# A change to a kernel

A Trainium2 kernel in raw Bass. Each change is traced through the code before it is run; then its result is given, and at the end why.

## The inputs

From the reference program:

~~~python
kernel_name = 'mk_vit_tower_d1_tok_img4096_r4_4be77d'
~~~

The reference program's inputs, by name, type and shape:

~~~text
x: float32 [64, 64, 64, 2]
L0_tok_A_abslog: float32 [64, 64]
L0_tok_A_phase: float32 [64, 64]
L0_attn_Wqkv: float32 [1024, 1088]
L0_attn_Wo: float32 [1024, 1024]
L0_ffn_A_w: float32 [512, 1024]
L0_ffn_B_w: float32 [1024, 512]
L0_ffn_Wq_w: float32 [16, 1024]
L0_ffn_keys: float32 [64, 16]
~~~

## The kernel

This version passes the check below. Parts that the changes do not touch are left out, as marked.

~~~python
import math
from contextlib import ExitStack
import numpy as np
import concourse.bass as bass
from concourse import mybir
F32 = mybir.dt.float32
F16 = mybir.dt.float16
I32 = mybir.dt.int32
ALU = mybir.AluOpType
ACT = mybir.ActivationFunctionType
AX = mybir.AxisListType.X
RMAX = bass.bass_isa.ReduceOp.max
P = 128
BATCH, SEQ, HID = 64, 64, 1024
MODES = 64
HEADS, DH = 32, 32
NE, RANK, TOPK, RDIM = 64, 8, 16, 16
BOT = NE * RANK
KT = HID // P
ZT = BOT // P
WO_PARTS = 4
TILES = BATCH * SEQ // P
# ... lines 23 to 25 left out
HALF = 512
NQ, NA, NB = 4, 16, 16
TK = NA + NB + NQ
HC = 4
# ... lines 30 to 32 left out
ROUND_13 = 1536.0
TWO_PI_HI = 6.28125
TWO_PI_LO = 2 * math.pi - TWO_PI_HI
# ... lines 36 to 54 stand in the diff
    users = BANKS[BANK_OF[user]]
    at = [u for u, _ in users].index(user)
    if not isinstance(i, int):
        return (i - STEADY[0]) * len(users) + uses_before(user, STEADY[0])
    return (sum(has(part, j) for j in range(FIRST, i) for _, part in users)
            + sum(has(part, i) for _, part in users[:at]))
def wait(eng, sem, value):
    if isinstance(value, int) and value <= 0:
        return
# ... lines 64 to 74 stand in the diff
    with ctx:
        def sb(name, shape, dt=F32):
            return ctx.enter_context(nc.sbuf_tensor(name, shape, dt))
        def sem(name):
            return ctx.enter_context(nc.semaphore(name))
        h_dram = nc.dram_tensor("h_rows", [BATCH * SEQ, HID], F32, kind="Internal").ap()
        QKV = HID + 2 * DH
        wqkv_s = sb("wqkv_s", [P, 2, KT, QKV], F16)
        wa_s = sb("wa_s", [P, 2, KT, BOT], F16)
        wr_s = sb("wr_s", [P, 2, KT, NE], F16)
        wb_s = sb("wb_s", [P, 2, ZT, HID], F16)
        wo_s = sb("wo_s", [P, 2, KT, HID], F16)
        stage = sb("stage", [P, KT * QKV])
# ... lines 88 to 93 left out
        RW, QW, AW, OW, BW = range(5)
# ... lines 95 to 97 left out
        def take(cols, dt=F32, rows=P):
            at = top[0]
            n = cols if dt == F32 else (cols + 1) // 2
            top[0] += n
            assert top[0] <= ARENA, top[0]
            v = arena[0:rows, at:at + n]
            return v if dt == F32 else v.bitcast(dt)
# ... lines 105 to 113 left out
        RW_ = NA * NB
# ... lines 115 to 118 left out
        krow = [take(HC * HALF) for _ in range(2)]
        wq_s = krow[1][0:RDIM, 0:HID]
        top[0] = at_parts
        turn, turn_abs, etab = (take(SEQ * TK).rearrange("p (h k) -> p h k", k=TK) for _ in range(3))
# ... lines 123 to 146 stand in the diff
        rs = take(16).rearrange("p (l k) -> p l k", l=2)
        half_neg = take(1)
        r_sc, r_w1, r_w2, r_sel, r_exp, r_gate = (take(NE) for _ in range(6))
        m8a, m8b = take(8), take(8)
        r_one = take(4)
        ps = ctx.enter_context(nc.psum_tensor("ps", [P, 8, HALF], F32))
        bank = {name: ps[:, n, :] for n, name in enumerate(BANKS)}
        full = {b: sem(f"{b}_full") for b in BANKS}
        free = {b: sem(f"{b}_free") for b in BANKS}
# ... lines 156 to 184 left out
        wo_hi, wo_lo = sem("wo_hi"), sem("wo_lo")
# ... lines 186 to 193 left out
        alibi_in = sem("alibi_in")
        h_loaded = sem("h_loaded")
        hres_loaded = sem("hres_loaded")
        out_stored = sem("out_stored")
        stats1, stats2 = sem("stats1"), sem("stats2")
        mv_ready = [sem("mean_var1"), sem("mean_var2")]
        rsd = [sem("rstd_steps1"), sem("rstd_steps2")]
# ... lines 201 to 213 stand in the diff
        PREPS = [(AW, g, 0) for g in range(KT)] + [(BW, g, part) for g in range(ZT) for part in range(HID // HALF)]
        def ffn_weight(w):
# ... lines 216 to 228 stand in the diff
            wait(eng, free[BANK_OF[user]], uses_before(user, i) + 1)
        def take_bank(eng, user, i):
            wait(eng, free[BANK_OF[user]], uses_before(user, i))
        def phase1_over(eng):
            eng.wait_ge(krow_ready, SEQ)
            for b in range(2):
                eng.wait_ge(k_stored[b], 64 * CHUNKS // 2)
        def apart(eng):
            eng.sem_inc(passed)
        block = ctx.enter_context(nc.Block())
        @block.sync
        def _(sp):
# ... lines 241 to 270 left out
            with sp.Fori(3, 3 + KT // 2) as j:
                for b in range(2):
# ... lines 273 to 276 left out
                    sp.dma_start(stage[:, bass.ds((n - 6) * HID, HID)],
                                 wo[bass.ds((n - 6) * P, P), :]).then_inc(wo_in, 16)
            for n in range(6 + KT, CHUNKS):
                store_k(n - 1, (n - 1) % 2)
            store_k(CHUNKS - 1, 1)
            phase1_over(sp)
# ... lines 283 to 302 stand in the diff
                    sp.dma_start_transpose(x1T.rearrange("p s k t -> p (s k) t"), x_rows).then_inc(x1_turned, 16)
# ... lines 304 to 319 stand in the diff
        def _(pe):
            eye = ident[:, :]
            pe.wait_ge(const_in, 16 * 5)
            for src, at in ((al_s, 0), (ph_s, 1)):
                for half in range(2):
                    mm = pe.matmul(ps[half * 64:half * 64 + 64, at, 0:SEQ], src, ident[0:SEQ, 0:SEQ],
# ... lines 326 to 369 left out
            def prepare(n):
                w, g, part = PREPS[n]
                src, _ = ffn_weight(w)
                if n in (0, KT):
                    pe.wait_ge(wscale, w + 1)
                if KT <= n < KT + 4:
                    take_bank(pe, f"s_{n % 4}", 1)
                wait(pe, prep_free, n - 3)
                for m in range(4):
                    mm = pe.transpose(bank[f"sc{n % 4}"][:, m * P:(m + 1) * P],
                                      src[:, 4 * part + m, g * P:(g + 1) * P], eye)
                mm.then_inc(prep_full, 1)
# ... lines 382 to 385 left out
            def product(dst, xt, w, ktiles, cols):
                return product_part(dst, xt, w, ktiles, cols, 0, ktiles)
            def product_part(dst, xt, w, ktiles, cols, k0, k1):
                for k in range(k0, k1):
                    for n, (s, ws) in enumerate(PASSES):
                        mm = pe.matmul(dst, xt[:, s, k, :], w[:, ws, k, cols],
                                       start=(k == 0 and n == 0), stop=(k == ktiles - 1 and n == 2))
# ... lines 393 to 405 stand in the diff
                    pe.wait_ge(blocks_zero, 1)
                preparing = isinstance(i, int) and i == 1
                if on("attn"):
# ... lines 409 to 432 stand in the diff
                    pe.wait_ge(prep_free, len(PREPS))
                if on("ffn"):
                    wait(pe, x2_turned, 16 * (i - 1))
                    take_bank(pe, "r", i)
                    fill("r", i, product(bank["small"][:, 0:NE], x2T, wr_s, KT, slice(0, NE)))
# ... lines 438 to 512 stand in the diff
            cp = ACT.Copy
            act.wait_ge(keys_T, 1)
            act.activation(keysT_s[:, :], ps[0:RDIM, 2, 0:NE], cp).then_inc(keys_Ts, 1)
            act.wait_ge(exponent_ready, 1)
            act.activation(etab, etab, ACT.Exp).then_inc(exp_done, 1)
# ... lines 518 to 551 left out
            def prepare(n):
                w, g, part = PREPS[n]
                act.wait_ge(prep_full, n + 1)
                act.activation(ffn_weight(w)[1][:, 0, g, part * HALF:(part + 1) * HALF], bank[f"sc{n % 4}"], cp,
                               scale=scales[:, w, 4:5]).then_inc(prep_hi, 1)
            def split_wo(m):
                n = KT // WO_PARTS
                act.activation(wo_s[:, 0, m * n:(m + 1) * n, :],
                               stage[:, m * n * HID:(m + 1) * n * HID].rearrange("p (k n) -> p k n", n=HID), cp,
                               scale=scales[:, OW, 4:5]).then_inc(wo_hi, 1)
            act.wait_ge(wscale, AW + 1)
# ... lines 563 to 577 stand in the diff
                    wait(act, x1_turned, 16 * (min(i + 1, TILES) if isinstance(i, int) else i + 1))
                    act.activation(x_rows[:, 0:HID], xn2, cp).then_inc(x2_hi, 1)
                if on("attn"):
                    filled(act, "kv", i)
# ... lines 582 to 590 stand in the diff
                        for n in range(4):
                            prepare(KT + n)
# ... lines 593 to 620 stand in the diff
                        wait(act, x2_turned, 16 * (i - 1))
                    elif on("attn"):
# ... lines 623 to 641 stand in the diff
            def link(ins, n):
                ins.then_inc(pool_steps, 1)
                pool.wait_ge(pool_steps, n)
# ... lines 645 to 680 left out
            with pool.Fori(1, CHUNKS // 2) as j:
                for b in range(2):
                    chunk(2 * j + b, b)
# ... lines 684 to 690 stand in the diff
                done, v, base = rsd[l], rs[:, l, :], 6 * (n)
                wait(pool, mv_ready[l], n + 1)
                apart(pool)
                pool.tensor_scalar(v[:, 0:1], mv[:, l, 1:2], EPS, None, ALU.add).then_inc(done, 1)
# ... lines 695 to 698 left out
                pool.wait_ge(done, base + 3)
                pool.tensor_tensor(v[:, 3:4], v[:, 2:3], v[:, 0:1], ALU.mult).then_inc(done, 1)
                pool.wait_ge(done, base + 4)
                apart(pool)
# ... lines 703 to 709 stand in the diff
                    scale_of_all(OW)
                if on("proj"):
                    rstd(1, i - 1)
                if isinstance(i, int) and i == 0:
                    scale_of_all(BW)
            steps(pool, step)
        @block.vector
        def _(dve):
            cnt = [0]
            def link(ins):
                cnt[0] += 1
                ins.then_inc(dve_steps, 1)
                dve.wait_ge(dve_steps, cnt[0])
# ... lines 723 to 843 left out
            def prepare(n):
                w, g, part = PREPS[n]
                cols, dst = slice(part * HALF, (part + 1) * HALF), ffn_weight(w)[1]
                dve.wait_ge(prep_hi, n + 1)
                dve.scalar_tensor_tensor(dst[:, 1, g, cols], bank[f"sc{n % 4}"], scales[:, w, 4:5],
                                         dst[:, 0, g, cols], ALU.mult, ALU.subtract).then_inc(prep_free, 1)
            for n in range(KT):
# ... lines 851 to 858 stand in the diff
            def norm_stats(l, src, n):
                for k in range(2):
                    dve.bn_stats(bn[:, l, 6 * k:6 * k + 6], src[:, k * HALF:(k + 1) * HALF]).then_inc(stats1, 1)
# ... lines 862 to 864 left out
            def normalise(l, src, dst, n, done):
                wait(dve, rsd[l], 6 * (n + 1))
                dve.tensor_scalar(dst, src, mv[:, l, 0:1], rs[:, l, 5:6], ALU.subtract, ALU.mult).then_inc(done, 1)
            def split_wo(m):
                n = KT // WO_PARTS
                cols = slice(m * n * HID, (m + 1) * n * HID)
                dve.wait_ge(wo_hi, m + 1)
                dve.scalar_tensor_tensor(wo_s[:, 1, m * n:(m + 1) * n, :].rearrange("p k n -> p (k n)"),
# ... lines 873 to 883 stand in the diff
                        ins = dve.tensor_tensor(k_blk[rows, 1, :, j, :],
# ... lines 885 to 900 stand in the diff
                    base = 8 * t
                    dve.tensor_scalar(r_sc, bank["small"][:, 0:NE], inv[RW], None, ALU.mult).then_inc(free["small"], 1)
                    emptied(dve, "r", i)
# ... lines 904 to 915 left out
                    dve.tensor_scalar(r_sel, r_w2, TAKEN, None, ALU.is_equal).then_inc(route, 1)
                    dve.tensor_scalar(r_exp, r_sc, m8a[:, 0:1], None, ALU.subtract).then_inc(route, 1)
                    wait(dve, route_exp, t + 1)
                    dve.scalar_tensor_tensor(r_gate, r_exp, 1.0, r_sel, ALU.mult, ALU.mult,
# ... lines 920 to 937 stand in the diff
                    dve.scalar_tensor_tensor(probs[:, cols], bank[f"sc{n}"], c_score, alibi[:, cols],
                                             ALU.mult, ALU.add).then_inc(free[f"sc{n}"], 1)
                p3 = probs.rearrange("p (h k) -> p h k", h=HEADS)
# ... lines 941 to 1015 stand in the diff
                    dve.tensor_tensor(scales[:, OW, 0:1], scales[:, OW, 1:2], scales[:, OW, 2:3],
# ... lines 1017 to 1025 stand in the diff
    return (base ** np.arange(1, n + 1, dtype=np.float64)).astype(np.float32)
def _constants():
    ident = np.eye(P, dtype=np.float32)
    pos = np.arange(SEQ)
    bias = _slopes(HEADS)[None, :, None] * (pos[None, None, :] - pos[:, None, None]).astype(np.float32)
    bias = np.where(pos[None, None, :] <= pos[:, None, None], bias, np.float32(-1e30)).astype(np.float32)
    alibi = np.concatenate([bias, bias]).reshape(P, HEADS * SEQ)
    powers = np.zeros((2, TK), np.float32)
    for cols, unit in ((A_COLS, NB), (Q_COLS, NA * NB), (B_COLS, 1)):
# ... lines 1035 to 1053 left out
~~~

## The check

Each version is built for the chip and then run in the instruction-level simulator with its race detector on. The run must end, and the outputs must be finite and agree with the reference within bounds. A version can fail by a data race, a semaphore race, a deadlock, NaN or inf, wrong values, a read of memory that it has not written, or a refusal by the build. The simulator fills memory that was never written with NaN and refuses most reads of bytes that still belong to an earlier tile. The race detector takes semaphore waits and drains, with what follows from them, as order. Queue order serves between TensorE's matmuls and transposes, except in the row-tile case below; on another engine it does not order a compute instruction's write after an earlier compute instruction's read, whatever the distance. It also counts as data races, when nothing orders them, two engines on one PSUM bank and 32-partition quadrant, reads included; two matmuls from different row tiles of one tiling mode into one bank and quadrant; and two Pool instructions in which different Q7 cores both read or both write the same 16 partitions, the cores being counted from each operand's start partition. A wait on an engine's compute instruction covers its earlier compute instructions. Most reads of SBUF or PSUM bytes last written under another tensor's name are refused, padding included.

## Change 1, to the kernel above

~~~diff
--- before.py
+++ after.py
@@ -36,19 +36,19 @@
 TURN = 6.283185
 TAKEN = -3.0e38
 FIRST, LAST = -1, TILES + 1
-STEADY = (3, TILES - 2)
+STEADY = (4, TILES - 2)
 def has(part, i):
     lo, hi = {"next": (-1, TILES - 2), "attn": (0, TILES - 1), "proj": (1, TILES), "ffn": (2, TILES + 1)}[part]
     return lo <= i <= hi
 BANKS = {
-    "turn": [("qT_0", "attn"), ("qT_1", "attn"), ("zT", "ffn")],
-    "wide0": [("q_0", "attn"), ("z", "ffn"), ("f_1", "ffn"), ("o_1", "proj")],
-    "wide1": [("q_1", "attn"), ("f_0", "ffn"), ("o_0", "proj")],
+    "wide0": [("z", "ffn"), ("f_0", "ffn")],
+    "wide1": [("q_0", "attn"), ("a_0", "proj"), ("o_0", "proj")],
+    "wide2": [("q_1", "attn"), ("a_1", "proj"), ("o_1", "proj")],
     "small": [("kv", "attn"), ("kT", "attn"), ("r", "ffn")],
-    "sc0": [("s_0", "attn"), ("p_0", "attn"), ("a_0", "attn")],
-    "sc1": [("s_1", "attn"), ("p_1", "attn"), ("a_1", "attn")],
-    "sc2": [("s_2", "attn"), ("p_2", "attn")],
-    "sc3": [("s_3", "attn"), ("p_3", "attn")],
+    "sc0": [("s_0", "attn")],
+    "sc1": [("s_1", "attn")],
+    "sc2": [("s_2", "attn")],
+    "sc3": [("s_3", "attn"), ("f_1", "ffn")],
 }
 BANK_OF = {user: bank for bank, users in BANKS.items() for user, _ in users}
 def uses_before(user, i):
@@ -64,11 +64,12 @@
     eng.wait_ge(sem, value)
 def steps(eng, body):
     for i in range(FIRST, STEADY[0]):
-        body(i, lambda part, i=i: has(part, i))
-    with eng.Fori(STEADY[0], STEADY[1]) as i:
-        body(i, lambda part: True)
+        body(i, i % 2, lambda part, i=i: has(part, i))
+    with eng.Fori(STEADY[0] // 2, STEADY[1] // 2) as j:
+        for odd in range(2):
+            body(2 * j + odd, odd, lambda part: True)
     for i in range(STEADY[1], LAST + 1):
-        body(i, lambda part, i=i: has(part, i))
+        body(i, i % 2, lambda part, i=i: has(part, i))
 def vit_layer(nc, x, abslog, phase, wqkv, wo, aw, bw, wq, keys,
               ident_c, alibi_c, times_c, out):
     ctx = ExitStack()
@@ -123,24 +124,25 @@
         top[0] = 0
         h_in = take(HID)
         h_res = take(HID)
-        h_mid = take(HID)
-        h_out = take(HID)
+        h_mid = [take(HID) for _ in range(2)]
         xn1, xn2 = h_in, take(HID)
+        x_rows = take(2 * HID, F16)
         x1T = take(2 * HID, F16).rearrange("p (s k t) -> p s k t", s=2, k=KT)
         x2T = take(2 * HID, F16).rearrange("p (s k t) -> p s k t", s=2, k=KT)
         attT = take(2 * HID, F16).rearrange("p (s k t) -> p s k t", s=2, k=KT)
+        qT = take(2 * HID, F16).rearrange("p (s g t) -> p s g t", s=2, g=KT)
+        z_rows = take(2 * BOT, F16)
         zT = take(2 * BOT, F16).rearrange("p (s k t) -> p s k t", s=2, k=ZT)
-        x_rows = take(2 * HID, F16)
-        q_then_p = take(HEADS * SEQ)
-        q_row = q_then_p[:, 0:HID]
-        qT = q_then_p[:, HID:2 * HID].bitcast(F16).rearrange("p (s g t) -> p s g t", s=2, g=KT)
-        pT = q_then_p.rearrange("p (u t) -> p u t", t=P)
+        HP = HEADS * SEQ // 2
+        p_rows = stage[:, 2 * HP * 2:2 * HP * 3].bitcast(F16).rearrange("t (p s w) -> t p s w", p=2, s=2)
+        pT = stage[:, 2 * HP * 3:2 * HP * 4].bitcast(F16).rearrange("w (p s u t) -> w p s u t", p=2, s=2, t=P)
         k_rep = take(4 * DH)
         k_blk = take(2 * 2 * 4 * SEQ, F16).rearrange("p (s b j k) -> p s b j k", s=2, b=2, j=4)
-        v_blk = take(2 * 2 * DH).rearrange("p (b m) -> p b m", b=2)
+        v_rows = take(2 * 2 * DH)
+        v_blk = [take(2 * 2 * 2 * DH, F16).rearrange("p (s w) -> p s w", s=2) for _ in range(2)]
         probs = take(HEADS * SEQ)
         alibi = take(HEADS * SEQ)
-        smax, ssum, srec = take(HEADS), take(HEADS), take(HEADS)
+        nmax, ssum, srec = take(HEADS), take(HEADS), take(HEADS)
         zg = take(BOT)
         bn = take(24).rearrange("p (l k) -> p l k", l=2)
         mv = take(4).rearrange("p (l k) -> p l k", l=2)
@@ -201,13 +203,16 @@
         xn1_ready, xn2_ready = sem("xn1_ready"), sem("xn2_ready")
         x1_hi, x1_lo, x1_turned = sem("x1_hi"), sem("x1_lo"), sem("x1_turned")
         x2_hi, x2_lo, x2_turned = sem("x2_hi"), sem("x2_lo"), sem("x2_turned")
-        hi_done = sem("hi_done")
+        z_hi, z_lo, z_turned = sem("z_hi"), sem("z_lo"), sem("z_turned")
+        probs_hi, probs_lo = sem("probs_hi"), sem("probs_lo")
+        probs_turned = [sem(f"probs_turned{p}") for p in range(2)]
+        q_hi, a_hi = sem("q_hi"), sem("a_hi")
         keys_copied = sem("keys_copied")
         keys_hi = sem("keys_hi")
+        v_hi, v_lo = sem("v_hi"), sem("v_lo")
         max_ready = sem("max_ready")
-        shifted = sem("shifted")
         exps_done = sem("exps_done")
-        sums = sem("sums")
+        recips = sem("recips")
         probs_ready = sem("probs_ready")
         route = sem("route")
         route_exp = sem("route_exp")
@@ -216,13 +221,6 @@
             if w == AW:
                 return stage_a.rearrange("p (m k) -> p m k", m=ZT), wa_s
             return stage[:, 0:ZT * HID].rearrange("p (m k) -> p m k", m=KT), wb_s
-        HI = [("qT_0", "attn"), ("qT_1", "attn"), ("zT", "ffn"), ("a_0", "attn"), ("a_1", "attn")]
-        def hi_after(user, i):
-            at = [u for u, _ in HI].index(user)
-            if not isinstance(i, int):
-                return (i - STEADY[0]) * len(HI) + hi_after(user, STEADY[0])
-            return (sum(has(part, j) for j in range(FIRST, i) for _, part in HI)
-                    + sum(has(part, i) for _, part in HI[:at + 1]))
         def filled(eng, user, i):
             wait(eng, full[BANK_OF[user]], uses_before(user, i) + 1)
         def emptied(eng, user, i):
@@ -283,20 +281,25 @@
             def load(dst, tile, done):
                 sp.dma_start(dst, h_dram[bass.ds(tile * P, P), :]).then_inc(done, 16)
             load(h_in, 0, h_loaded)
-            sp.dma_start(alibi, alibi_c).then_inc(alibi_in, 16)
-            def step(i, on):
+            alibi_v = alibi_c.rearrange("t (p g r w) -> p r t g w", p=2, g=4, r=2)
+            for n in range(4):
+                sp.dma_start(alibi[:, n * HALF:(n + 1) * HALF].rearrange("t (g w) -> t g w", g=4),
+                             alibi_v[n // 2, n % 2]).then_inc(alibi_in, 16)
+            def step(i, odd, on):
                 if isinstance(i, int) and i == 0:
                     sp.wait_ge(wo_lo, WO_PARTS // 2)
                     sp.dma_start(stage[:, 0:ZT * HID].rearrange("p (m k) -> p m k", m=KT),
                                  bw.rearrange("(m p) k -> p m k", p=P)).then_inc(b_in, 16)
                 if on("ffn"):
                     wait(sp, x2_lo, i - 1)
+                    apart(sp)
                     if not isinstance(i, int) or i > 2:
                         filled(sp, "z", i - 1)
                     apart(sp)
                     sp.dma_start_transpose(x2T.rearrange("p s k t -> p (s k) t"), x_rows).then_inc(x2_turned, 16)
                 if on("next"):
                     wait(sp, x1_lo, i + 2)
+                    apart(sp)
                     if on("attn"):
                         filled(sp, "q_1", i)
                     apart(sp)
@@ -304,16 +307,33 @@
                     if not isinstance(i, int) or i + 2 < TILES:
                         load(h_in, i + 2, h_loaded)
                 if on("ffn"):
-                    emptied(sp, "f_0", i)
+                    wait(sp, z_lo, i - 1)
                     apart(sp)
-                    emptied(sp, "f_1", i)
-                    sp.dma_start(out[bass.ds((i - 2) * P, P), :], h_out).then_inc(out_stored, 16)
+                    if not isinstance(i, int) or i > 2:
+                        filled(sp, "f_1", i - 1)
+                    apart(sp)
+                    sp.dma_start_transpose(zT.rearrange("p s k t -> p (s k) t"), z_rows).then_inc(z_turned, 16)
                 if on("attn"):
                     if on("proj"):
                         emptied(sp, "o_0", i)
                         apart(sp)
                         emptied(sp, "o_1", i)
+                        apart(sp)
                     load(h_res, i, hres_loaded)
+                    for p in range(2):
+                        wait(sp, probs_lo, 2 * i + p + 1)
+                        apart(sp)
+                        if on("proj"):
+                            filled(sp, f"a_{p}", i)
+                        apart(sp)
+                        sp.dma_start_transpose(pT[:, p].rearrange("w s u t -> w (s u) t"),
+                                               p_rows[:, p].rearrange("t s w -> t (s w)")).then_inc(probs_turned[p], 16)
+                if on("ffn"):
+                    emptied(sp, "f_0", i)
+                    apart(sp)
+                    emptied(sp, "f_1", i)
+                    apart(sp)
+                    sp.dma_start(out[bass.ds((i - 2) * P, P), :], h_mid[odd]).then_inc(out_stored, 16)
             steps(sp, step)
             sp.wait_ge(out_stored, 16 * TILES)
         @block.tensor
@@ -393,13 +413,47 @@
                 return mm
             def fill(user, i, mm):
                 mm.then_inc(full[BANK_OF[user]], 1)
-            def turn(user, i, src, k0, nk):
-                take_bank(pe, user, i)
-                for k in range(nk):
-                    mm = pe.transpose(bank[BANK_OF[user]][:, k * P:(k + 1) * P],
-                                      src[:, (k0 + k) * P:(k0 + k + 1) * P], eye)
-                fill(user, i, mm)
-            def step(i, on):
+            def q_tiles(user, m0, m1):
+                for m in range(m0, m1):
+                    for k in range(KT):
+                        for n, (s, ws) in enumerate(PASSES):
+                            mm = pe.matmul(bank[BANK_OF[user]][:, (m % 4) * P:(m % 4 + 1) * P],
+                                           wqkv_s[:, ws, k, m * P:(m + 1) * P], x1T[:, s, k, :],
+                                           start=(k == 0 and n == 0), stop=(k == KT - 1 and n == 2))
+                return mm
+            def scores(i, p):
+                for r in range(2):
+                    take_bank(pe, f"s_{2 * p + r}", i)
+                emptied(pe, f"q_{p}", i)
+                if p == 0:
+                    emptied(pe, "kT", i)
+                apart(pe)
+                for g in range(4):
+                    for m, (s, ks) in enumerate(PASSES):
+                        for r in range(2):
+                            rows = slice(r * 64, (r + 1) * 64)
+                            for b in range(2):
+                                mm = pe.matmul(bank[f"sc{2 * p + r}"][b * 64:(b + 1) * 64, g * P:(g + 1) * P],
+                                               qT[rows, s, 4 * p + g, b * 64:(b + 1) * 64],
+                                               k_blk[rows, ks, b, 2 * r:2 * r + 2, :].rearrange("p j k -> p (j k)"),
+                                               start=(m == 0), stop=(m == 2))
+                            if g == 3 and m == 2:
+                                fill(f"s_{2 * p + r}", i, mm)
+            def attend(i, p, odd):
+                wait(pe, probs_turned[p], 16 * i)
+                if p == 0:
+                    wait(pe, v_lo, i)
+                take_bank(pe, f"a_{p}", i)
+                att = bank[BANK_OF[f"a_{p}"]].rearrange("p (c b t) -> p c b t", c=4, b=2)
+                for b in range(2):
+                    for m, (s, vs) in enumerate(PASSES):
+                        for r in range(2):
+                            mm = pe.matmul(att[r * 64:(r + 1) * 64, :, b, :],
+                                           v_blk[1 - odd][:, vs, b * 2 * DH:(b + 1) * 2 * DH],
+                                           pT[:, p, s, 4 * r:4 * r + 4, b * 64:(b + 1) * 64],
+                                           start=(m == 0), stop=(m == 2))
+                fill(f"a_{p}", i, mm)
+            def step(i, odd, on):
                 if isinstance(i, int) and i == 0:
                     pe.wait_ge(wqkv_lo, KT)
                     pe.wait_ge(router_lo, 1)
@@ -409,24 +463,22 @@
                     wait(pe, x1_turned, 16 * (i + 1))
                     take_bank(pe, "kv", i)
                     fill("kv", i, product(bank["small"][:, 0:2 * DH], x1T, wqkv_s, KT, slice(HID, QKV)))
-                if on("attn"):
                     take_bank(pe, "q_0", i)
-                    for k in range(KT):
-                        mm = product_part(bank["wide0"], x1T, wqkv_s, KT, slice(0, HALF), k, k + 1)
-                        if k == KT - 1:
+                    for m in range(4):
+                        mm = q_tiles("q_0", m, m + 1)
+                        if m == 3:
                             fill("q_0", i, mm)
-                        if preparing and k % 2:
-                            prepare(KT + k // 2)
+                        if preparing:
+                            prepare(KT + m)
                     wait(pe, keys_copied, i + 1)
-                    turn("kT", i, k_rep, 0, 1)
-                if on("attn"):
+                    take_bank(pe, "kT", i)
+                    fill("kT", i, pe.transpose(bank["small"][:, 0:P], k_rep, eye))
                     take_bank(pe, "q_1", i)
-                    product_part(bank["wide1"], x1T, wqkv_s, KT, slice(HALF, HID), 0, 4)
+                    q_tiles("q_1", 4, 6)
                     if preparing:
                         for n in (4, 5):
                             prepare(KT + n)
-                if on("attn"):
-                    fill("q_1", i, product_part(bank["wide1"], x1T, wqkv_s, KT, slice(HALF, HID), 4, KT))
+                    fill("q_1", i, q_tiles("q_1", 6, 8))
                 if preparing:
                     for n in (6, 7):
                         prepare(KT + n)
@@ -438,75 +490,27 @@
                     take_bank(pe, "z", i)
                     product_part(bank["wide0"], x2T, wa_s, KT, slice(0, BOT), 0, 2)
                 if on("attn"):
-                    emptied(pe, "q_0", i)
-                    turn("qT_0", i, q_row, 0, 4)
-                if on("ffn"):
-                    product_part(bank["wide0"], x2T, wa_s, KT, slice(0, BOT), 2, 6)
-                if on("attn"):
-                    emptied(pe, "q_1", i)
-                    turn("qT_1", i, q_row, 4, 4)
-                if on("ffn"):
-                    fill("z", i, product_part(bank["wide0"], x2T, wa_s, KT, slice(0, BOT), 6, KT))
-                def scores(n):
-                    take_bank(pe, f"s_{n}", i)
-                    emptied(pe, f"qT_{n // 2}", i)
-                    if n == 0:
-                        emptied(pe, "kT", i)
-                    for g in range(2):
-                        for b in range(2):
-                            for m, (s, ks) in enumerate(PASSES):
-                                mm = pe.matmul(bank[f"sc{n}"][b * 64:(b + 1) * 64, g * 256:(g + 1) * 256],
-                                               qT[:, s, 2 * n + g, b * 64:(b + 1) * 64],
-                                               k_blk[:, ks, b, :, :].rearrange("p j k -> p (j k)"),
-                                               start=(m == 0), stop=(m == 2))
-                    fill(f"s_{n}", i, mm)
-                if on("attn"):
-                    scores(0)
-                    scores(1)
-                if on("ffn"):
-                    emptied(pe, "z", i)
-                    turn("zT", i, zg, 0, ZT)
-                if on("attn"):
-                    scores(2)
-                    scores(3)
-                if on("ffn"):
-                    emptied(pe, "zT", i)
-                    take_bank(pe, "f_0", i)
-                    product_part(bank["wide1"], zT, wb_s, ZT, slice(0, HALF), 0, 2)
-                if on("ffn"):
-                    fill("f_0", i, product_part(bank["wide1"], zT, wb_s, ZT, slice(0, HALF), 2, ZT))
-                    take_bank(pe, "f_1", i)
-                    product_part(bank["wide0"], zT, wb_s, ZT, slice(HALF, HID), 0, 2)
-                if on("ffn"):
-                    fill("f_1", i, product_part(bank["wide0"], zT, wb_s, ZT, slice(HALF, HID), 2, ZT))
+                    scores(i, 0)
+                    scores(i, 1)
+                if on("proj"):
+                    attend(i, 0, odd)
+                    attend(i, 1, odd)
+                if on("ffn"):
+                    fill("z", i, product_part(bank["wide0"], x2T, wa_s, KT, slice(0, BOT), 2, KT))
                 if on("proj"):
                     if isinstance(i, int) and i == 1:
                         pe.wait_ge(wo_lo, WO_PARTS)
-                    emptied(pe, "a_1", i - 1)
+                    emptied(pe, "a_1", i)
                     take_bank(pe, "o_0", i)
                     fill("o_0", i, product(bank["wide1"], attT, wo_s, KT, slice(0, HALF)))
                     take_bank(pe, "o_1", i)
-                    fill("o_1", i, product(bank["wide0"], attT, wo_s, KT, slice(HALF, HID)))
-                if on("attn"):
-                    for u in range(4):
-                        wait(pe, probs_ready, 4 * i + u + 1)
-                        take_bank(pe, f"p_{u}", i)
-                        for m in range(4):
-                            mm = pe.transpose(bank[f"sc{u}"][:, m * P:(m + 1) * P],
-                                              probs[:, (4 * u + m) * P:(4 * u + m + 1) * P], eye)
-                        fill(f"p_{u}", i, mm)
-                    for u in range(4):
-                        emptied(pe, f"p_{u}", i)
-                        if u == 0:
-                            emptied(pe, "kv", i)
-                        att = bank[f"sc{u // 2}"].rearrange("p (c b t) -> p c b t", c=4, b=2)
-                        for b in range(2):
-                            for m in range(2):
-                                mm = pe.matmul(att[m * 64:(m + 1) * 64, 2 * (u % 2):2 * (u % 2) + 2, b, :],
-                                               v_blk[:, b, :], pT[:, 4 * u + m:4 * u + 4:2, b * 64:(b + 1) * 64],
-                                               start=True, stop=True)
-                        if u % 2 == 1:
-                            fill(f"a_{u // 2}", i, mm)
+                    fill("o_1", i, product(bank["wide2"], attT, wo_s, KT, slice(HALF, HID)))
+                if on("ffn"):
+                    wait(pe, z_turned, 16 * (i - 1))
+                    take_bank(pe, "f_0", i)
+                    fill("f_0", i, product(bank["wide0"], zT, wb_s, ZT, slice(0, HALF)))
+                    take_bank(pe, "f_1", i)
+                    fill("f_1", i, product(bank["sc3"], zT, wb_s, ZT, slice(HALF, HID)))
             steps(pe, step)
         @block.scalar
         def _(act):
@@ -563,15 +567,12 @@
             for n in range(KT):
                 prepare(n)
             phase1_over(act)
-            def hi(user, i, dst):
+            def hi(user, i, dst, done):
                 filled(act, user, i)
-                act.activation(dst, bank[BANK_OF[user]], cp).then_inc(hi_done, 1)
-            def evac(user, i, dst):
-                filled(act, user, i)
-                act.activation(dst, bank[BANK_OF[user]], cp).then_inc(free[BANK_OF[user]], 1)
+                act.activation(dst, bank[BANK_OF[user]], cp).then_inc(done, 1)
             def halves(t, k0, nk):
                 return t[:, 0, k0:k0 + nk, :].rearrange("p k t -> p (k t)")
-            def step(i, on):
+            def step(i, odd, on):
                 preparing = isinstance(i, int) and i == 1
                 if on("ffn"):
                     wait(act, xn2_ready, i - 1)
@@ -582,9 +583,11 @@
                     act.activation(k_rep.rearrange("p (j d) -> p j d", j=4),
                                    bank["small"][:, 0:DH].unsqueeze(1).broadcast_to([P, 4, DH]),
                                    cp).then_inc(keys_copied, 1)
+                    wait(act, v_lo, i)
                     for b in range(2):
                         for m in range(2):
-                            ins = act.activation(v_blk[m * 64:(m + 1) * 64, b, m * DH:(m + 1) * DH],
+                            at = (2 * b + m) * DH
+                            ins = act.activation(v_rows[m * 64:(m + 1) * 64, at:at + DH],
                                                  bank["small"][b * 64:(b + 1) * 64, DH:2 * DH], cp)
                     ins.then_inc(free["small"], 1)
                     if preparing:
@@ -593,28 +596,24 @@
                     if isinstance(i, int) and i == 0:
                         act.wait_ge(wscale, OW + 1)
                         split_wo(0)
-                    evac("q_0", i, q_row[:, 0:HALF])
+                    hi("q_0", i, halves(qT, 0, 4), q_hi)
                     filled(act, "kT", i)
                     for j in range(4):
                         rows = slice(j * 32, j * 32 + 32)
                         ins = act.activation(k_blk[rows, 0, :, j, :],
                                              bank["small"][rows, 0:P].rearrange("p (b k) -> p b k", b=2), cp)
                     ins.then_inc(keys_hi, 1)
+                    emptied(act, "kv", i)
+                    act.activation(v_blk[odd][:, 0, :], v_rows, cp).then_inc(v_hi, 1)
                     if isinstance(i, int) and i == 0:
                         split_wo(1)
-                if on("attn"):
                     if preparing:
                         for n in range(4, 8):
                             prepare(KT + n)
-                    evac("q_1", i, q_row[:, HALF:HID])
-                    hi("qT_0", i, halves(qT, 0, 4))
-                if on("ffn"):
-                    wait(act, route, 8 * (i - 2) + 6)
-                    act.activation(r_exp, r_exp, ACT.Exp).then_inc(route_exp, 1)
-                if on("attn"):
-                    hi("qT_1", i, halves(qT, 4, 4))
+                    hi("q_1", i, halves(qT, 4, 4), q_hi)
                     if isinstance(i, int) and i == 0:
                         split_wo(2)
+                        split_wo(3)
                 if on("next"):
                     wait(act, xn1_ready, i + 2)
                     if on("ffn"):
@@ -623,19 +622,31 @@
                         wait(act, x1_turned, 16 * (i + 1))
                     act.activation(x_rows[:, 0:HID], xn1, cp).then_inc(x1_hi, 1)
                 if on("ffn"):
-                    filled(act, "zT", i)
-                    act.activation(halves(zT, 0, ZT), bank["turn"], cp).then_inc(hi_done, 1)
-                if on("attn"):
-                    for n in range(2):
-                        wait(act, shifted, 2 * i + n + 1)
-                        v = probs[:, n * 1024:(n + 1) * 1024]
-                        act.activation(v, v, ACT.Exp).then_inc(exps_done, 1)
+                    wait(act, route, 8 * (i - 2) + 6)
+                    act.activation(r_exp, r_exp, ACT.Exp).then_inc(route_exp, 1)
+                if on("proj"):
+                    for p in range(2):
+                        hi(f"a_{p}", i, halves(attT, 4 * p, 4), a_hi)
+                def exps(n):
+                    wait(act, max_ready, 2 * i + n + 1)
+                    for h in range(n * 16, (n + 1) * 16):
+                        v = probs[:, h * SEQ:(h + 1) * SEQ]
+                        ins = act.activation(v, v, ACT.Exp, bias=nmax[:, h:h + 1], accum_out=ssum[:, h:h + 1])
+                    ins.then_inc(exps_done, 1)
+                if on("attn"):
+                    exps(0)
+                if on("ffn"):
+                    emptied(act, "z", i)
+                    wait(act, z_turned, 16 * (i - 2))
+                    act.activation(z_rows[:, 0:BOT], zg, cp).then_inc(z_hi, 1)
+                if on("attn"):
+                    exps(1)
                     if isinstance(i, int) and i == 0:
-                        split_wo(3)
-                    for u in range(4):
-                        evac(f"p_{u}", i, pT[:, 4 * u:4 * u + 4, :].rearrange("p u t -> p (u t)"))
-                    for u in range(2):
-                        hi(f"a_{u}", i, halves(attT, 4 * u, 4))
+                        act.wait_ge(wo_lo, WO_PARTS)
+                    for p in range(2):
+                        wait(act, probs_ready, 2 * i + p + 1)
+                        wait(act, probs_turned[p], 16 * i)
+                        act.activation(p_rows[:, p, 0, :], probs[:, p * HP:(p + 1) * HP], cp).then_inc(probs_hi, 1)
             steps(act, step)
         @block.gpsimd
         def _(pool):
@@ -684,7 +695,7 @@
             scale_of_all(AW)
             phase1_over(pool)
             link(pool.memset(k_blk, 0.0), 4)
-            link(pool.memset(v_blk, 0.0), 5)
+            link(pool.memset(v_rows, 0.0), 5)
             pool.memset(half_neg, -0.5).then_inc(blocks_zero, 1)
             pool.wait_ge(blocks_zero, 1)
             def rstd(l, n):
@@ -703,7 +714,7 @@
                 pool.tensor_scalar(v[:, 4:5], v[:, 3:4], -0.5, 1.5, ALU.mult, ALU.add).then_inc(done, 1)
                 pool.wait_ge(done, base + 5)
                 pool.tensor_tensor(v[:, 5:6], v[:, 1:2], v[:, 4:5], ALU.mult).then_inc(done, 1)
-            def step(i, on):
+            def step(i, odd, on):
                 if on("next"):
                     rstd(0, i + 1)
                 if isinstance(i, int) and i == -1:
@@ -851,8 +862,8 @@
                 prepare(n)
             link(dve.scalar_tensor_tensor(c_score, inv[QW], SOFT_SCALE, inv[QW], ALU.mult, ALU.mult))
             phase1_over(dve)
-            def lo(user, i, t, k0, nk):
-                wait(dve, hi_done, hi_after(user, i))
+            def lo(user, i, t, k0, nk, done, count):
+                wait(dve, done, count)
                 dve.tensor_tensor(t[:, 1, k0:k0 + nk, :].rearrange("p k t -> p (k t)"), bank[BANK_OF[user]],
                                   t[:, 0, k0:k0 + nk, :].rearrange("p k t -> p (k t)"),
                                   ALU.subtract).then_inc(free[BANK_OF[user]], 1)
@@ -873,11 +884,15 @@
                                          stage[:, cols], scales[:, OW, 4:5],
                                          wo_s[:, 0, m * n:(m + 1) * n, :].rearrange("p k n -> p (k n)"),
                                          ALU.mult, ALU.subtract).then_inc(wo_lo, 1)
-            def step(i, on):
+            def step(i, odd, on):
+                if on("ffn"):
+                    wait(dve, x2_hi, i - 1)
+                    dve.tensor_tensor(x_rows[:, HID:2 * HID], xn2, x_rows[:, 0:HID], ALU.subtract).then_inc(x2_lo, 1)
                 if on("next"):
                     wait(dve, h_loaded, 16 * (i + 2))
                     norm_stats(0, h_in, i + 1)
                 if on("attn"):
+                    lo("q_0", i, qT, 0, 4, q_hi, 2 * i + 1)
                     wait(dve, keys_hi, i + 1)
                     for j in range(4):
                         rows = slice(j * 32, j * 32 + 32)
@@ -885,16 +900,21 @@
                                                 bank["small"][rows, 0:P].rearrange("p (b k) -> p b k", b=2),
                                                 k_blk[rows, 0, :, j, :], ALU.subtract)
                     ins.then_inc(free["small"], 1)
-                if on("ffn"):
-                    wait(dve, x2_hi, i - 1)
-                    dve.tensor_tensor(x_rows[:, HID:2 * HID], xn2, x_rows[:, 0:HID], ALU.subtract).then_inc(x2_lo, 1)
+                    wait(dve, v_hi, i + 1)
+                    dve.tensor_tensor(v_blk[odd][:, 1, :], v_rows, v_blk[odd][:, 0, :], ALU.subtract).then_inc(v_lo, 1)
                 if on("next"):
                     normalise(0, h_in, xn1, i + 1, xn1_ready)
                 if isinstance(i, int) and i == 0:
                     split_wo(0)
+                    split_wo(1)
                 if isinstance(i, int) and i == 1:
                     for n in range(KT, len(PREPS)):
                         prepare(n)
+                if on("attn"):
+                    lo("q_1", i, qT, 4, 4, q_hi, 2 * i + 2)
+                if isinstance(i, int) and i == 0:
+                    split_wo(2)
+                    split_wo(3)
                 if on("ffn"):
                     t = i - 2
                     filled(dve, "r", i)
@@ -920,18 +940,6 @@
                                              accum_out=r_one[:, 0:1]).then_inc(route, 1)
                     wait(dve, route, base + 7)
                     dve.reciprocal(r_one[:, 1:2], r_one[:, 0:1]).then_inc(route, 1)
-                if on("attn"):
-                    lo("qT_0", i, qT, 0, 4)
-                    if isinstance(i, int) and i == 0:
-                        split_wo(1)
-                    lo("qT_1", i, qT, 4, 4)
-                if on("ffn"):
-                    wait(dve, route, base + 8)
-                    filled(dve, "z", i)
-                    dve.scalar_tensor_tensor(zg.rearrange("p (e r) -> p e r", r=RANK),
-                                             bank["wide0"].rearrange("p (e r) -> p e r", r=RANK), r_one[:, 1:2],
-                                             r_gate.unsqueeze(2).broadcast_to([P, NE, RANK]),
-                                             ALU.mult, ALU.mult).then_inc(free["wide0"], 1)
                 def biased(n):
                     filled(dve, f"s_{n}", i)
                     cols = slice(n * HALF, (n + 1) * HALF)
@@ -941,75 +949,86 @@
                 def row_max(n):
                     emptied(dve, f"s_{2 * n + 1}", i)
                     hh = slice(n * 16, (n + 1) * 16)
-                    dve.tensor_reduce(smax[:, hh], p3[:, hh, :], AX, ALU.max).then_inc(max_ready, 1)
+                    dve.tensor_reduce(nmax[:, hh], p3[:, hh, :], AX, ALU.max, negate=True).then_inc(max_ready, 1)
                 if on("attn"):
                     if isinstance(i, int) and i == 0:
-                        dve.wait_ge(alibi_in, 16)
+                        dve.wait_ge(alibi_in, 16 * 4)
                     biased(0)
                     biased(1)
-                if on("ffn"):
-                    lo("zT", i, zT, 0, ZT)
-                if on("attn"):
                     row_max(0)
+                if on("proj"):
+                    for p in range(2):
+                        lo(f"a_{p}", i, attT, 4 * p, 4, a_hi, 2 * (i - 1) + p + 1)
+                if on("attn"):
                     biased(2)
                     biased(3)
-                if on("attn"):
                     row_max(1)
+                if on("ffn"):
+                    wait(dve, route, base + 8)
+                    filled(dve, "z", i)
+                    wait(dve, z_lo, i - 2)
+                    dve.scalar_tensor_tensor(zg.rearrange("p (e r) -> p e r", r=RANK),
+                                             bank["wide0"].rearrange("p (e r) -> p e r", r=RANK), r_one[:, 1:2],
+                                             r_gate.unsqueeze(2).broadcast_to([P, NE, RANK]),
+                                             ALU.mult, ALU.mult).then_inc(free["wide0"], 1)
                 if on("next"):
                     wait(dve, x1_hi, i + 2)
                     dve.tensor_tensor(x_rows[:, HID:2 * HID], xn1, x_rows[:, 0:HID], ALU.subtract).then_inc(x1_lo, 1)
-                def result(n, user):
+                if on("ffn"):
+                    wait(dve, z_hi, i - 1)
+                    dve.tensor_tensor(z_rows[:, BOT:2 * BOT], zg, z_rows[:, 0:BOT], ALU.subtract).then_inc(z_lo, 1)
+                def scale(n):
+                    wait(dve, exps_done, 2 * i + n + 1)
+                    hh = slice(n * 16, (n + 1) * 16)
+                    dve.reciprocal(srec[:, hh], ssum[:, hh]).then_inc(recips, 1)
+                    wait(dve, recips, 2 * i + n + 1)
+                    dve.tensor_tensor(p3[:, hh, :], p3[:, hh, :],
+                                      srec[:, hh].unsqueeze(2).broadcast_to([P, 16, SEQ]),
+                                      ALU.mult).then_inc(probs_ready, 1)
+                def low_probs(n):
+                    wait(dve, probs_hi, 2 * i + n + 1)
+                    dve.tensor_tensor(p_rows[:, n, 1, :], probs[:, n * HP:(n + 1) * HP], p_rows[:, n, 0, :],
+                                      ALU.subtract).then_inc(probs_lo, 1)
+                def middle(n):
+                    user = f"o_{n}"
                     filled(dve, user, i)
                     cols = slice(n * HALF, (n + 1) * HALF)
-                    dve.scalar_tensor_tensor(h_out[:, cols], bank[BANK_OF[user]], c_ffn, h_mid[:, cols],
+                    dve.scalar_tensor_tensor(h_mid[1 - odd][:, cols], bank[BANK_OF[user]], c_proj, h_res[:, cols],
                                              ALU.mult, ALU.add).then_inc(free[BANK_OF[user]], 1)
-                if on("ffn"):
+                    emptied(dve, user, i)
+                    dve.bn_stats(bn[:, 1, 6 * n:6 * n + 6], h_mid[1 - odd][:, cols]).then_inc(stats2, 1)
+                def result(n):
+                    user = f"f_{n}"
+                    filled(dve, user, i)
+                    cols = slice(n * HALF, (n + 1) * HALF)
+                    dve.scalar_tensor_tensor(h_mid[odd][:, cols], bank[BANK_OF[user]], c_ffn, h_mid[odd][:, cols],
+                                             ALU.mult, ALU.add).then_inc(free[BANK_OF[user]], 1)
+                if on("attn"):
+                    scale(0)
+                if on("proj"):
+                    wait(dve, hres_loaded, 16 * i)
                     wait(dve, out_stored, 16 * (i - 2))
-                    result(0, "f_0")
-                if on("attn"):
-                    for n in range(2):
-                        wait(dve, max_ready, 2 * i + n + 1)
-                        hh = slice(n * 16, (n + 1) * 16)
-                        dve.tensor_tensor(p3[:, hh, :], p3[:, hh, :],
-                                          smax[:, hh].unsqueeze(2).broadcast_to([P, 16, SEQ]),
-                                          ALU.subtract).then_inc(shifted, 1)
-                if on("ffn"):
-                    result(1, "f_1")
-                if on("attn"):
-                    for n in range(2):
-                        hh = slice(n * 16, (n + 1) * 16)
-                        wait(dve, exps_done, 2 * i + n + 1)
-                        dve.tensor_reduce(ssum[:, hh], p3[:, hh, :], AX, ALU.add).then_inc(sums, 1)
-                        wait(dve, sums, 4 * i + 2 * n + 1)
-                        dve.reciprocal(srec[:, hh], ssum[:, hh]).then_inc(sums, 1)
-                        wait(dve, sums, 4 * i + 2 * n + 2)
-                        for u in (2 * n, 2 * n + 1):
-                            hh = slice(u * 8, (u + 1) * 8)
-                            dve.tensor_tensor(p3[:, hh, :], p3[:, hh, :],
-                                              srec[:, hh].unsqueeze(2).broadcast_to([P, 8, SEQ]),
-                                              ALU.mult).then_inc(probs_ready, 1)
+                    middle(0)
+                if on("attn"):
+                    low_probs(0)
+                    scale(1)
+                if on("proj"):
+                    middle(1)
+                    wait(dve, stats2, 2 * i)
+                    apart(dve)
+                    dve.bn_aggr(mv[:, 1, :], bn[:, 1, :]).then_inc(mv_ready[1], 1)
+                if on("attn"):
+                    low_probs(1)
+                if on("proj"):
+                    normalise(1, h_mid[1 - odd], xn2, i - 1, xn2_ready)
+                if on("ffn"):
+                    result(0)
+                    result(1)
                 if isinstance(i, int) and i == 0:
                     dve.wait_ge(b_in, 16)
                     weight_max(BW, stage[:, 0:ZT * HID])
                     weight_scale(BW)
                     link(dve.scalar_tensor_tensor(c_ffn, inv[AW], FFN_SCALE, inv[BW], ALU.mult, ALU.mult))
-                if on("proj"):
-                    wait(dve, hres_loaded, 16 * i)
-                    for n, user in ((0, "o_0"), (1, "o_1")):
-                        filled(dve, user, i)
-                        cols = slice(n * HALF, (n + 1) * HALF)
-                        dve.scalar_tensor_tensor(h_mid[:, cols], bank[BANK_OF[user]], c_proj, h_res[:, cols],
-                                                 ALU.mult, ALU.add).then_inc(free[BANK_OF[user]], 1)
-                        emptied(dve, user, i)
-                        dve.bn_stats(bn[:, 1, 6 * n:6 * n + 6], h_mid[:, cols]).then_inc(stats2, 1)
-                    wait(dve, stats2, 2 * i)
-                    apart(dve)
-                    dve.bn_aggr(mv[:, 1, :], bn[:, 1, :]).then_inc(mv_ready[1], 1)
-                if on("attn"):
-                    lo("a_0", i, attT, 0, 4)
-                    lo("a_1", i, attT, 4, 4)
-                if on("proj"):
-                    normalise(1, h_mid, xn2, i - 1, xn2_ready)
                 if isinstance(i, int) and i == -1:
                     link(dve.tensor_reduce(scales[:, OW, 2:3], stage[:, wo_cut:KT * HID], AX, ALU.max,
                                            apply_absolute_value=True))
@@ -1017,9 +1036,6 @@
                                       ALU.max).then_inc(wmax, 1)
                     weight_scale(OW)
                     link(dve.tensor_tensor(c_proj, inv[QW], inv[OW], ALU.mult))
-                if isinstance(i, int) and i == 0:
-                    split_wo(2)
-                    split_wo(3)
             steps(dve, step)
 def _slopes(n):
     base = 2.0 ** (-2.0 ** (-(math.log2(n) - 3)))
~~~

### Trace

1. Hunks in order.
   - STEADY becomes (4, 30) and BANKS is redrawn as eight banks, with `turn` gone and `wide2` new.
   - `steps` unrolls by two and passes `odd`.
   - The arena gets `h_mid[2]`, `qT`, `z_rows`, `v_rows` and `v_blk[2]`. `p_rows` and `pT` move into `stage`.
   - New semaphores cover z, probs, q, a, v and recips. `hi_done`, `shifted` and `sums` go.
   - SP loads alibi in four pieces and adds z and probs DMA transposes.
   - PE makes qT directly, splits scores by row half, and defers `attend` by one step.
   - ACT does exp per head with `accum_out`. Pool clears `v_rows`. DVE is reordered.

2. Bank counts. `uses_before` needs the PE fill order to match the lists. PE fills q_0, a_0, o_0 (wide1); q_1, a_1, o_1 (wide2); kv, kT, r (small); z, f_0 (wide0); s_3, f_1 (sc3). All match. In the loop at i=4, `filled(sp,"f_1",i-1)` gives -2+7+1 = 6. By hand: s_3 at 0..3 and f_1 at 2 are five uses, then f_1(3) is the sixth. The loop runs j=2..14, so i=4..29, and the tail starts at 30.

3. Space. Up to the end of alibi the old arena is 16640 words. The new one is 5120+5120+1024+640+384+2048+2048 = 16384, so it shrinks. `p_rows` is stage words 4096:6144 and `pT` is 6144:8192, below 8704. Each holds 4096 fp16, which is 2·2·1024 and 2·2·8·128.

4. Is stage still in use when `p_rows` is written? The wo parts 2 and 3 lie there. At step 0 ACT has `act.wait_ge(wo_lo, WO_PARTS)` before it writes, and DVE ran all four `split_wo` earlier in that step. bw takes words 0:4096 after wo_lo 2. No overlap remains.

5. Layout of scores. Bank 2p+r, column g·128+j·64+k, holds head 16p+4g+2r+j. The alibi view `"t (p g r w) -> p r t g w"` uses the same order, and DVE waits 64 for the four DMAs. The transpose gives block u=4r+g with partitions (j,k). `v_rows[m*64..., (2b+m)*DH...]` is block diagonal over the same (m,k). The output lands at partition r·64+m·32+d, column c=g, which is feature (4p+g)·128+r·64+m·32+d, as attT and wo need.

6. Accumulation flags. In `scores` each bank has one row half r, and b picks different quadrants; for a fixed g the three passes finish before the next g starts with `start`. In `attend`, r picks quadrants, and b=0 is complete before b=1 clears the bits. `q_tiles` completes each m before the next. The Trainium skill (PSUM) says a `first_mm` clears bits, not data, so finished columns survive. In `scores` two row tiles never enter one bank, since r selects the bank.

7. v buffers. Step i writes `v_blk[i%2]`. Step i-1's attend read the same parity, and ACT passed `filled a_1` of step i-1 before writing. PE reads `v_blk[1-odd]` after v_lo ≥ i, which is tile i-1. `v_rows` is rewritten after v_lo ≥ i, which follows v_hi. ACT's read back is guarded by `emptied(act,"kv",i)`; the next increment of that semaphore needs kT, which itself takes the bank after kv.

8. Probs on DVE: does `biased` in step i follow `low_probs(1)` of step i-1, a read on the same engine? For i≥2, normalise(1) follows `low_probs(1)`, and its xn2_ready leads to x2_hi, on which DVE waits at step start. At i=1 the linked weight steps of step 0 (`dve.wait_ge(dve_steps...)`) cover it. ACT's read is covered by probs_hi.

9. p_rows and pT. ACT waits probs_turned[p] ≥ 16i, the transposes of steps 0..i-1, before overwriting. SP waits `filled a_p` of step i before replacing pT, and PE waits 16i before reading. Each DMA on the semaphore is issued only after the earlier one was waited for. All transposes sit on the one SP stream.

10. h_mid. Step i writes `h_mid[1-odd]`, and result uses `h_mid[odd]`, filled at i-1. The overwrite at step i+1 waits out_stored 16(i-1), exactly the stores of steps 2..i. `h_res` waits 16i, and load i is issued after both o banks are emptied.

11. Other overwrites.
   - qT is rewritten after filled q_0(i), which covers PE's scores of i-1.
   - attT is rewritten after filled a_0(i), later on PE than o_1(i-1).
   - zg waits z_lo ≥ i-2, every earlier one, and z_rows waits z_turned 16(i-2).
   - zT waits f_1(i-1).
   - ssum is rewritten after max_ready, later on DVE than its reciprocal; nmax after exps_done.
   - x_rows at i=32 has no x1 turn in between, but xn2_ready(31) follows o_1(31), behind PE's x2_turned wait.

12. Deadlock, step 1. PE runs prepare(8..11) inside q_0, then kT, then 12 and 13, fills q_1, then 14 and 15. ACT runs 8..11, hi q_0, keys, v_hi, 12..15, hi q_1. DVE runs lo q_0, keys, v, 8..15, lo q_1. prepare(12) needs prep_free 9, behind keys_hi, which needs only kT. sc3 at step 1 needs one free, from step 0.

13. Deadlock, middle step. PE does scores 0 and 1, attends, then z, o and f. DVE does biased 0/1, lo a, biased 2/3, zg, x1_lo, z_lo, scale(0), middle(0), low_probs(0), scale(1), middle(1), low_probs(1), normalise, results. ACT does hi a, exps(0), z_hi, exps(1), probs_hi. low_probs(0) needs exps(1), whose row_max(1) is earlier on DVE. SP turns x2, x1, z, loads h_res after o_1, then turns probs, on which only the next step waits. No cycle shows. Step 0: bw waits for wo_lo 2, which DVE gives before it waits for b_in.

14. Operands. fp16 DMA transposes go from SP to SBUF, with 128 partitions. ACT bias is [128,1] SBUF. Every DVE pair of SBUF inputs starts in one quadrant. Masked -1e30 entries give exp 0 with finite sums, and `ssum` is overwritten if `accum_out` restarts per instruction. The Trainium skill does not say that it restarts. The fp16 hi/lo pairs keep the split precision, and c_score and c_proj need no new factor, since no scale moved.

15. Left out: the place of `stage_a`, and phase 1 uses of the renumbered banks. No printed line shows a conflict.

16. No fault was reached. The riskiest new access is PE's deferred read of pT and the old v buffer, closed by `wait(pe, probs_turned[p], 16 * i)` and ACT's `filled` on a_1. The forecast is a pass, with residual risk in `accum_out` and the unprinted arena lines.

Verdict before the run: it passes the check (chance of passing: 77 in 100).

### Result

The version passed the check. It also gave the right result on a Trainium2 chip.

## Why change 1 passed

A near version failed with a semaphore race:

~~~text
SemaphoreRace: PE (I-1556) waits for semaphore $186 probs_turned >= 16, which can be met by SP (I-247) (incremented it to 16) and also by SP (I-250) (incremented it to 32): on hardware the wait may pass after either.
~~~

From that version to this one (the hunks that bear on the fault; 3 others are left out):

~~~diff
--- before.py
+++ after.py
@@ -205,5 +205,6 @@
         x2_hi, x2_lo, x2_turned = sem("x2_hi"), sem("x2_lo"), sem("x2_turned")
         z_hi, z_lo, z_turned = sem("z_hi"), sem("z_lo"), sem("z_turned")
-        probs_hi, probs_lo, probs_turned = sem("probs_hi"), sem("probs_lo"), sem("probs_turned")
+        probs_hi, probs_lo = sem("probs_hi"), sem("probs_lo")
+        probs_turned = [sem(f"probs_turned{p}") for p in range(2)]
         q_hi, a_hi = sem("q_hi"), sem("a_hi")
         keys_copied = sem("keys_copied")
@@ -315,16 +319,19 @@
                         apart(sp)
                         emptied(sp, "o_1", i)
+                        apart(sp)
                     load(h_res, i, hres_loaded)
                     for p in range(2):
                         wait(sp, probs_lo, 2 * i + p + 1)
+                        apart(sp)
                         if on("proj"):
                             filled(sp, f"a_{p}", i)
                         apart(sp)
                         sp.dma_start_transpose(pT[:, p].rearrange("w s u t -> w (s u) t"),
-                                               p_rows[:, p].rearrange("t s w -> t (s w)")).then_inc(probs_turned, 16)
+                                               p_rows[:, p].rearrange("t s w -> t (s w)")).then_inc(probs_turned[p], 16)
                 if on("ffn"):
                     emptied(sp, "f_0", i)
                     apart(sp)
                     emptied(sp, "f_1", i)
+                    apart(sp)
                     sp.dma_start(out[bass.ds((i - 2) * P, P), :], h_mid[odd]).then_inc(out_stored, 16)
             steps(sp, step)
@@ -434,5 +441,5 @@
                                 fill(f"s_{2 * p + r}", i, mm)
             def attend(i, p, odd):
-                wait(pe, probs_turned, 16 * (2 * (i - 1) + p + 1))
+                wait(pe, probs_turned[p], 16 * i)
                 if p == 0:
                     wait(pe, v_lo, i)
@@ -639,5 +646,5 @@
                     for p in range(2):
                         wait(act, probs_ready, 2 * i + p + 1)
-                        wait(act, probs_turned, 16 * (2 * i + p - 1))
+                        wait(act, probs_turned[p], 16 * i)
                         act.activation(p_rows[:, p, 0, :], probs[:, p * HP:(p + 1) * HP], cp).then_inc(probs_hi, 1)
             steps(act, step)
~~~

The easiest place to break was the pair of probability transposes that SP issues each step. In this version each half has its own semaphore, `.then_inc(probs_turned[p], 16)`. SP issues half p of step i only after `probs_lo`. That follows `probs_hi`, and ACT reaches `probs_hi` only past `wait(act, probs_turned[p], 16 * i)`. Each semaphore therefore has at most one transpose in flight, and `wait(pe, probs_turned[p], 16 * i)` can be met only by step i-1's.

The near version used one semaphore. At step 0 ACT's wait for p=1 was `16 * (2 * i + p - 1)` = 0, so nothing made the second transpose wait for the first. PE's first attend waited for 16·(0+0+1) = 16. The message names PE's wait for 16 and two SP instructions, reaching 16 and 32. Counts of 16 and 32 are the semaphore's first two increments, and SP's first two transposes on it are the two of step 0.

The message gives the checker's rule: a wait must not be meetable by an increment that it does not count and that is ordered neither after the wait nor after the increments it counts. The Trainium skill (DMA) gives the chip's reason. A transfer's engines finish independently, and two DMAs in flight on one semaphore can fill each other's count, so PE could read `pT` before its half had landed. The near version on a chip: not run.

The trace in hindsight. The forecast was right. Step 9 decided it: it found that each DMA on a `probs_turned` semaphore is issued only after the earlier one was waited for, which is what the near version lacked. Step 12 is false in "behind keys_hi, which needs only kT": DVE's `prepare(8)`, which gives `prep_free` 9, also stands behind `wait(dve, v_hi, i + 1)` and the `rsd` wait in `normalise`. ACT's `keys_hi` likewise follows its prepares 8 to 11 and `q_0`. No cycle results. The recounts in steps 2, 3, 10 and 11 hold. Step 14 left open whether `accum_out` restarts for each instruction, and step 15 rested on left-out lines (`stage_a`, phase 1). The pass and the correct chip result settle both for this kernel.

To carry over. When a change issues two DMAs per step and consumers wait on each separately, check whether the second can be issued before the first has fully landed. If it can, give them separate semaphores, each with at most one DMA in flight, or make the second wait for the first.
